# A change to a kernel

A Trainium2 kernel in raw Bass. Each change is traced through the code before it is run; then its result is given, and at the end why.

## The inputs

From the reference program:

~~~python
kernel_name = 'mk_xattn_ffn_d1_seqx_r4_b34ea5'
~~~

The reference program's inputs, by name, type and shape:

~~~text
x: float32 [8, 256, 256]
ctx_1024: float32 [8, 77, 256]
L0_xattn_ln_gamma: float32 [256]
L0_xattn_ln_beta: float32 [256]
L0_xattn_w_q: float32 [256, 1024]
L0_xattn_w_kv: float32 [256, 2048]
L0_xattn_w_out: float32 [1024, 256]
L0_xattn_b_out: float32 [256]
L0_xattn_gate: float32 [1]
L0_ffn_w_gate: int32 [768, 256]
L0_ffn_w_up: int32 [768, 256]
L0_ffn_w_down: int32 [256, 768]
~~~

## The kernel

This version passes the check below. Parts that the changes do not touch are left out, as marked.

~~~python
from contextlib import ExitStack
import concourse.bass as bass
from concourse import mybir
F32 = mybir.dt.float32
F32R = mybir.dt.float32r
I32 = mybir.dt.int32
ACT = mybir.ActivationFunctionType
ALU = mybir.AluOpType
AXIS_X = mybir.AxisListType.X
P = 128
BANK = 512
HEADS = 16
EPS = 1e-5
RSQRT_SEED = 0x5F3759DF
HOISTED = 2
MISC_BANKS = (6, 7, 3)
SCORE_BANKS = (0, 1, 2)
LAST_BANKS = (4, 5, 7, 6, 0, 1)
LAST_X1T_BANKS = (0, 2)
LAST_DOWN_BANKS = (2, 3)
FORMER_DOWN_BANK = 1
PE_ORDER = "T0 S2 T1 X1T S3 V0 XT G0 G1 G2 T2 G3 S0 T3 G4 G5 V1 S1 O0 O1 D0 D1".split()
DVE_ORDER = "LN1 M2 LN Z2 X1 M3 O0 H0 Z3 H1 H2 M0 H3 H4 O1 Z0 H5 M1 R0 Z1 R1 AG Y0 Y1".split()
# ... lines 24 to 30 stand in the diff
PE_IN_PIECES = "D0.7 D1.7".split()
ACT_END = ("E3.7 t0.7 t1.7 t2.7 h0.7 C2.7 t3.7 h1.7 C3.7 h2.7 t4.7 h3.7 O1.7 h4.7 xa t5.7 xb h5.7 "
           "t0.8 t1.8 h0.8 t2.8 h1.8 t3.8 h2.8 t4.8 h3.8 t5.8 h4.8 h5.8").split()
DVE_END = ("Z3.7 H0.7 H1.7 H2.7 H3.7 H4.7 O1.7 R0.7 na0 na1 na2 na3 na4 na5 na6 na7 na8 na9 na10 na11 R1.7 nb0 nb1 la nb2 nb3 "
           "nb4 nb5 nb6 nb7 nb8 nb9 nb10 nb11 lb xa H5.7 xb H0.8 Y0.7 H1.8 Y1.7 H2.8 H3.8 H4.8 H5.8 Y0.8 Y1.8").split()
POOL_END = "P3.7 h0.7 h1.7 B.7 h2.7 h3.7 h4.7 h5.7 h0.8 h1.8 h2.8 h3.8 h4.8 h5.8".split()
PE_START = "v0 XT v1 v2 v3 S0 v4 FL S1 v5 v6 v7 v8 v9".split()
ACT_START = "Ta X v0 v1 v2 v3 Tb v4 E0 v5 TG E1 v6 v7 v8 v9".split()
DVE_START = "LN B0 B1 B2 BC M0 BR s4 M1 Z0 Z1 s5 s6 s7 BI".split()
POOL_START = "XS F0 F1 F2 VZ Ta X Tb RZ P0 P1".split()
ACT_TS = "1 3 5 6 8 10 12 13 15".split()
STATS_AFTER = "k2 w0 w1 k3 k4 w2 t2 t3".split()
# ... lines 43 to 49 stand in the diff
def xattn_ffn_kernel(nc, x, ctx_in, ln_gamma, ln_beta, w_q, w_kv, w_out, b_out, gate,
                     w_gate, w_up, w_down, out):
    B, S, D = x.shape
    K = ctx_in.shape[1]
    INNER = w_q.shape[1]
    DH = INNER // HEADS
    HID = w_gate.shape[0]
    DC = D // P
    NT = S // P
    IC = INNER // P
    FC = HID // P
    HK = HEADS * K
    HG = HEADS // 2
    HB = HG // 2
    CR = B * K
    RC = (CR + P - 1) // P
    HALF = B // 2
    HC = HALF * K
    SCALE = DH ** -0.5
    NU = 2 * NT
    GK = HG * K
    BK = HB * K
    Q = NT * P
    WP = 4
    WK_AT = (0, 1, 2, 4, 6, IC)
# ... lines 75 to 77 left out
    HALVES = 2
    HR = HG // HALVES
    NEW = K - KEYS_WHOLE
    ROOMS = 2
    NEXT = HALVES * K
    assert KEYS_WHOLE + NEW == K
    V_LOADS = HALVES + HG
    assert HALVES * KEYS_WHOLE == P and 0 < HR * NEW <= KEYS_WHOLE
    assert HB * K <= BANK and DC == 2 and NT == 2 and 2 * DH == P and RC == VS + 1 and K <= P
# ... lines 87 to 91 left out
    with whole:
        def sem(name):
            return whole.enter_context(nc.semaphore(name))
        def sb(name, shape, dt=F32, where=whole):
            return where.enter_context(nc.sbuf_tensor(name, shape, dt))
# ... lines 97 to 100 left out
        ident = sb("ident", [P, P])
# ... lines 102 to 127 left out
        with parts_in:
            ctx_raw = sb("ctx_raw", [P, RC, D], where=parts_in)
            wk_raw = sb("wk_raw", [P, DC, INNER], where=parts_in)
            wk_hi = sb("wk_hi", [P, DC, INNER], F32R, where=parts_in)
            wk_lo = sb("wk_lo", [P, DC, INNER], F32R, where=parts_in)
            wq_raw = sb("wq_raw", [P, DC, INNER], where=parts_in)
        t_all = sb("t_all", [P, DC, B, HK])
        with before_loop:
# ... lines 136 to 141 left out
            wd_raw = sb("wd_raw", [P, DC, HID], where=before_loop)
            ct_hi = sb("ct_hi", [P, DC, CR], F32R, where=before_loop)
            ct_lo = sb("ct_lo", [P, DC, CR], F32R, where=before_loop)
# ... lines 145 to 152 left out
        v_whole = sb("v_whole", [P, 2, HR * DH])
        v_rest = sb("v_rest", [P, 2, HR * DH])
# ... lines 155 to 157 left out
        pt = sb("pt", [P, HR + 1, Q])
        rest = sb("rest", [P, ROOMS, P])
        sb("pt_gap", [P, (HG - HR - 1) * Q - ROOMS * P])
# ... lines 161 to 167 left out
        x1_hat = sb("x1_hat", [P, NT, D])
# ... lines 169 to 174 left out
        tanh_g = sb("tanh_g", [P, 2, Q])
# ... lines 176 to 181 left out
        spare = sb("spare", [P, 1])
        ps = whole.enter_context(nc.psum_tensor("ps", [P, 8, BANK], F32))
        ps_p = ps[:, 4:6, :]
        s_in = {n: sem(f"in_{n}") for n in "wq wv wo wg wu wd small".split()}
        s_ctx = [sem("in_ctx_first"), sem("in_ctx_rest")]
        s_wk = [sem(f"in_wk_{i}") for i in range(WP)]
        s_xs = [sem(f"x_for_stats_{i}") for i in range(4)]
        s_vrow = [sem(f"v_rows_{r}_stored") for r in range(RC)]
        s_ident0, s_ident = sem("ident_zeroed"), sem("ident_ready")
# ... lines 191 to 196 stand in the diff
        s_large = [sem(f"largest_of_{n}") for n in ("wg", "wu", "wd")]
        s_row, s_rows = sem("largest_of_a_partition"), sem("largest_of_partitions_transposed")
        s_flag = sem("inexact_flag_step")
        s_wf = [sem(f"{n}_in_place") for n in ("wg", "wu", "wd")]
        s_tgate, s_bias = sem("tanh_gate_ready"), sem("bias_ready")
        s_stat, s_aggr, s_ln = sem("x_stats_done"), sem("x_aggr_done"), sem("x_norm_step")
        xln_in, xres_in, v_in, y_out = sem("xln_in"), sem("xres_in"), sem("v_in"), sem("y_out")
        scores_done, pv_done = sem("scores_done"), sem("pv_done")
        pt_done, pt_rest_done = sem("pt_done"), sem("pt_rest_done")
        v_zeroed, rest_zeroed = sem("v_rest_zeroed"), sem("rest_zeroed")
        xt_done, x2t_done, gu_done = sem("xt_done"), sem("x2t_done"), sem("gu_done")
        down_done, proj_done = sem("down_done"), sem("proj_done")
        max_done, sub_done, sum_done, rec_done = sem("max_done"), sem("sub_done"), sem("sum_done"), sem("rec_done")
        olo_done, x2lo_done, gated, hid_done = sem("olo_done"), sem("x2lo_done"), sem("gated"), sem("hid_done")
        x1_done, stat_done, ln_step, x1hat_done = sem("x1_done"), sem("stat_done"), sem("ln_step"), sem("x1hat_done")
        aggr_done, spare_cleared = sem("aggr_done"), sem("spare_cleared")
        consts_set = sem("consts_set")
        xhat_done, y_done = sem("xhat_done"), sem("y_done")
        exp_done, ohi_done = sem("exp_done"), sem("ohi_done")
        pt_copied, pt_rest_copied = sem("pt_copied"), sem("pt_rest_copied")
        thi_done, tanh_done, hhi_done = sem("thi_done"), sem("tanh_done"), sem("hhi_done")
        x2hi_done, xn_done, xnhi_done = sem("x2hi_done"), sem("xn_done"), sem("xnhi_done")
        probs_done, rest_done = sem("probs_whole_done"), sem("probs_rest_done")
        tlo_done, hlo_done = sem("tlo_done"), sem("hlo_done")
        xres_biased, xnlo_done = sem("xres_biased"), sem("xnlo_done")
        shared = [n for n in PE_ORDER if n in ("X1T", "XT", "G0", "G1", "G2", "G3", "G4", "G5", "D0", "D1", "O0", "O1")]
        bank = {n: MISC_BANKS[i % len(MISC_BANKS)] for i, n in enumerate(shared)}
        def last_user(b, name):
            at = shared.index(name) - len(MISC_BANKS)
            while at >= 0:
                n, k = shared[at], int(shared[at][1]) if shared[at][1].isdigit() else 0
# ... lines 228 to 231 left out
                if isinstance(b, int) and b == 0 and n in stand_in:
                    m = stand_in[n]
                    return (s_act, by_act[m]) if m in by_act else (s_dve, by_dve[m])
# ... lines 235 to 241 left out
                at -= len(MISC_BANKS)
# ... lines 243 to 247 left out
        jobs = [("ctx", r) for r in range(RC)]
        for step in "k0 k1 k2 w0 w1 k3 k4 w2 w3 k5 k6 k7".split():
            jobs += [("k" if step[0] == "k" else "wq", int(step[1:]))]
        jobs += [("t", i, n, c) for i in range(IC) for n in range(2) for c in range(DC)]
        first_t, last_t = jobs.index(("t", 0, 0, 0)), len(jobs) - 1
        first_v = len(jobs)
        jobs += [("v", r, n) for r in range(RC) for n in range(2)]
        last_v = len(jobs) - 1
        first_f = len(jobs)
        stand_in = {n: first_f + i for i, n in enumerate(m for m in PE_ORDER if m == "X1T" or m[0] in "GD")}
        copied_at = {"X1" if n == "X1T" else ("H" if n[0] == "G" else "Y") + n[1]: m for n, m in stand_in.items()}
        jobs += [(w, f) for w in ("wg", "wu", "wd") for f in range(FC // 2)]
        other = MISC_BANKS[0]
        def banks_of(n):
            j = jobs[n]
# ... lines 263 to 269 stand in the diff
            if j[0] == "t":
                at = 2 * ((n - first_t) % 4)
                return [at, at + 1]
            if j[0] == "v":
                at = V_BANKS[n - first_v]
                return [other if at is None else at]
            return [bank[{m: n for n, m in stand_in.items()}[n]]]
        def job_of(token):
            if token[0] == "v":
                return first_v + int(token[1:])
# ... lines 280 to 286 left out
        by_act = {n: i + 1 for i, n in enumerate(act_jobs)}
        by_dve = {n: i + 1 for i, n in enumerate(dve_jobs)}
        holder, before = {}, []
        for n in range(len(jobs)):
            before.append(sorted({holder[k] for k in banks_of(n) if k in holder}))
            holder.update({k: n for k in banks_of(n)})
        def evacuated(eng, n):
            if n in by_act:
                eng.wait_ge(s_act, by_act[n])
            if n in by_dve:
                eng.wait_ge(s_dve, by_dve[n])
# ... lines 298 to 307 left out
        def tanh_of(b, f):
            return t_all[:, 1, f, 0:Q] if last(b) else tanh_g[:, f % 2, :]
        def gate_up_psum(b, f):
            return ps[:, LAST_BANKS[f], :] if last(b) else ps[:, bank[f"G{f}"], :]
        def tile(t):
            return slice(t * P, (t + 1) * P)
        def down_psum(b, t):
            if last(b):
                return ps[:, LAST_DOWN_BANKS[t], 0:D]
            return ps[:, FORMER_DOWN_BANK if b == B - 1 and t == 0 else bank[f"D{t}"], 0:D]
        def x1t_psum(t):
            return ps[:, LAST_X1T_BANKS[t], 0:DC * P].rearrange("p (c q) -> p c q", c=DC)
        def rows(r):
            return min(P, CR - r * P)
        def psum_of(n):
            j, b = jobs[n], banks_of(n)[0]
            if j[0] == "ctx":
                return ps[:, b, 0:DC * P].rearrange("p (c r) -> p c r", c=DC)[:, :, 0:rows(j[1])]
            if j[0] == "v":
                return ps[0:rows(j[1]), b, :]
            if j[0] == "k":
                return ps[:, b:b + 2, 0:HC]
            if j[0] == "t":
                return ps[:, b:b + 2, 0:HC].rearrange("p e (b k) -> p e b k", k=K)
            return ps[:, b, :].rearrange("p (c r) -> p c r", c=2)
        def v_slot(r):
            return r if r < VS else VS - 2
        def target(n):
            j = jobs[n]
# ... lines 337 to 346 left out
        def parts(n):
            j = jobs[n]
            if j[0] == "ctx":
                cols = slice(j[1] * P, j[1] * P + rows(j[1]))
                return [(psum_of(n), ct_hi[:, :, cols], ct_lo[:, :, cols])]
# ... lines 352 to 354 left out
            pairs = slice(2 * j[1], 2 * j[1] + 2)
# ... lines 356 to 366 left out
        def start(order, stages):
            for name in order:
# ... lines 369 to 371 left out
                elif part == "next":
# ... lines 373 to 375 left out
        def finish(order, stages):
            for token in order:
                name, _, b = token.partition(".")
                part, fn, *args = stages[name]
                if b:
                    fn(int(b), *args)
                else:
                    fn(*args)
# ... lines 384 to 398 left out
        def first_round(order, stages):
            body(order, stages, 0, ffn=False)
        def other_rounds(order, stages, later=()):
            for b in range(1, B - 1):
                body(order, stages, b)
            body(order, stages, B - 1, nxt=False, later=later)
        block = whole.enter_context(nc.Block())
        @block.sync
        def _(sp):
            def weights_in_place(i):
# ... lines 409 to 412 left out
                for f in range(FC // 2):
                    evacuated(sp, first_f + i * FC // 2 + f)
                sp.dma_start((wg, wu, wd)[i][:].bitcast(F32), (wg_t, wu_t, wd_t)[i][:]).then_inc(s_wf[i], 16)
            def load_res(b):
                if isinstance(b, int) and b == 0:
                    sp.wait_ge(s_job, last_v + 1)
# ... lines 419 to 435 left out
            def load_v_whole(n):
                if isinstance(n, int) and n == 1:
                    weights_in_place(0)
                    weights_in_place(1)
                    for s in s_vrow:
                        sp.wait_ge(s, 16)
                if isinstance(n, int) and n == 0:
                    sp.wait_ge(v_zeroed, 1)
                wait(sp, pv_done, 2 * n)
                v_rows = v_scratch.rearrange("(b k) n -> b k n", k=K)[n]
                whole_keys = (slice(NEW, K), slice(0, KEYS_WHOLE))
                for r in range(HALVES):
# ... lines 448 to 458 stand in the diff
                load_v_whole(n)
                for r in range(HALVES):
                    load_v_rest(n, r)
            w_kv_rows = w_kv.rearrange("(c p) n -> p c n", p=P)
            whole_rows = ctx_rows[0:(RC - 1) * P, :].rearrange("(r p) d -> p r d", p=P)
            sp.dma_start(ctx_raw[:, 0:CTX_FIRST, :], whole_rows[:, 0:CTX_FIRST, :]).then_inc(s_ctx[0], 16)
            for i in range(WP):
                cols = slice(i * INNER // WP, (i + 1) * INNER // WP)
                sp.dma_start(wk_raw[:, :, cols], w_kv_rows[:, :, cols]).then_inc(s_wk[i], 16)
                if i == 0:
                    sp.dma_start(ctx_raw[:, CTX_FIRST:RC - 1, :], whole_rows[:, CTX_FIRST:RC - 1, :]).then_inc(s_ctx[1], 16)
                    sp.dma_start(ctx_raw[0:rows(RC - 1), RC - 1, :], ctx_rows[(RC - 1) * P:CR, :]).then_inc(s_ctx[1], 16)
# ... lines 471 to 485 left out
            sp.dma_start(bias[:], b_out.rearrange("(a n) -> a n", a=1).to_broadcast([P, D])).then_inc(s_in["small"], 16)
            for b in range(5, B):
                sp.wait_ge(s_stat, NT * (b - 3))
                load_room(b)
            sp.wait_ge(s_job, last_t + 1)
            out_rows = w_out.rearrange("(g n e r d) m -> e g r d n m", g=2, e=2, r=HALVES, d=DH)
            def load_wo(*which):
                for i in which:
                    for e in range(2):
# ... lines 495 to 513 stand in the diff
            first_round(SP_ORDER, stages)
            other_rounds(SP_ORDER, stages)
            body(SP_ORDER, stages, B, now=False, nxt=False)
            sp.wait_ge(y_out, 16 * (B - 1 + NT))
# ... lines 518 to 523 stand in the diff
                for m in before[n]:
                    evacuated(pe, m)
                if n >= first_f:
                    claim(0, {m: s for s, m in stand_in.items()}[n])
                    pe.wait_ge(xn_done, DC)
                o = psum_of(n)
                if kind == "ctx":
                    m = rows(j[1])
                    if j[1] in (0, CTX_FIRST):
                        pe.wait_ge(*((s_ctx[0], 16) if j[1] == 0 else (s_ctx[1], 32)))
                    for c in range(DC):
# ... lines 535 to 551 stand in the diff
                    for a in range(2):
                        i = 2 * j[1] + a
                        for c in range(DC):
                            ins = nc.tensor.transpose(o[:, a, c * P:(c + 1) * P],
                                                      wq_raw[:, c, i * P:(i + 1) * P], ident[:])
                if kind == "t":
                    i, half, c = j[1:]
                    if half == 0 and c == 0:
                        evacuated(pe, jobs.index(("k", i)))
                        evacuated(pe, jobs.index(("wq", i // 2)))
                    cols = slice(half * HC, (half + 1) * HC)
                    ws = slice(c * P, (c + 1) * P)
                    terms = ((wqt_hi, kt_hi), (wqt_lo, kt_hi), (wqt_hi, kt_lo))
                    for at, (w, k) in enumerate(terms):
                        for e in range(2):
                            ds = slice(e * DH, (e + 1) * DH)
                            ins = mm(ps[:, banks_of(n)[e], 0:HC], w[ds, i, ws], k[ds, i, cols],
                                     start=at == 0, stop=at == len(terms) - 1)
                if kind == "v":
                    if n == first_v:
                        pe.wait_ge(s_wvl, 1)
                    cols = slice(j[2] * BANK, (j[2] + 1) * BANK)
                    rs = slice(j[1] * P, j[1] * P + rows(j[1]))
                    for c in range(DC):
                        mm(o, ct_hi[:, c, rs], wv_hi[:, c, cols], start=c == 0, stop=False)
                        mm(o, ct_hi[:, c, rs], wv_lo[:, c, cols], start=False, stop=False)
                        ins = mm(o, ct_lo[:, c, rs], wv_hi[:, c, cols], start=False, stop=c == DC - 1)
                if kind in ("wg", "wu", "wd"):
# ... lines 580 to 584 left out
                    for a in range(2):
                        for c in range(2):
                            if kind == "wd":
                                f = 2 * j[1] + a
                                ins = nc.tensor.transpose(o[:, a, c * P:(c + 1) * P],
                                                          wd_raw[:, c, f * P:(f + 1) * P], ident[:])
                            else:
                                raw = wg_raw if kind == "wg" else wu_raw
                                ins = nc.tensor.transpose(o[:, c, a * P:(a + 1) * P],
                                                          raw[:, 2 * j[1] + a, c * P:(c + 1) * P], ident[:])
# ... lines 595 to 611 stand in the diff
                user = last_user(b, name)
                if user:
                    pe.wait_ge(*user)
            def scores(b, u):
                g, t = divmod(u, NT)
                if u == 0:
                    pe.wait_ge(xnhi_done, b + 1)
                if t == 0:
                    pe.wait_ge(thi_done, 2 * b + g + 1)
                if isinstance(b, int) and b == 0 and u == 1:
                    evacuated(pe, first_v + V_BANKS.index(SCORE_BANKS[2]))
                qs = slice(t * P, (t + 1) * P)
                for r in range(2):
                    o = ps[:, score_bank(b, u, r), 0:BK]
                    wait(pe, sub_done, 2 * NU * b + 2 * u + r + 1 - len(SCORE_BANKS))
                    cols = slice((g * HG + r * HB) * K, (g * HG + (r + 1) * HB) * K)
                    for c in range(DC):
                        mm(o, xn_hi[:, c, qs], t_hi[:, c, cols], start=c == 0, stop=False)
                    if t == 0 and r == 0:
                        pe.wait_ge(tlo_done, 2 * b + g + 1)
                    for c in range(DC):
                        mm(o, xn_hi[:, c, qs], t_lo[:, c, cols], start=False, stop=False)
                    if u == 0 and r == 0:
                        pe.wait_ge(xnlo_done, b + 1)
                    for c in range(DC):
                        ins = mm(o, xn_lo[:, c, qs], t_hi[:, c, cols], start=False, stop=c == DC - 1)
                    ins.then_inc(scores_done, 1)
            def transpose_probs(b, g, t):
                u = NT * g + t
                pe.wait_ge(probs_done, NU * b + u + 1)
                if isinstance(b, int) and b == 0 and u == 0:
                    for at in (4, 5):
                        evacuated(pe, last_v - V_BANKS[::-1].index(at))
# ... lines 645 to 648 left out
                for j in range(HR):
                    ins = nc.tensor.transpose(ps_p[:, 0, j * P:(j + 1) * P], probs[:, u, j * NEXT + NEW:j * NEXT + NEW + P], ident[:])
                ins.then_inc(pt_done, 1)
                pe.wait_ge(rest_done, NU * b + u + 1)
                nc.tensor.transpose(ps_p[:, 1, t * P:(t + 1) * P], rest[:, (NU * b + u) % ROOMS, :], ident[:]).then_inc(pt_rest_done, 1)
            def values(b, g):
# ... lines 655 to 658 left out
                for pair in range(2):
                    for keys in (v_whole, v_rest):
                        for e in range(2):
                            j = 2 * pair + e
                            at = j if keys is v_whole else HR
                            for r in range(HALVES):
                                half = slice(r * KEYS_WHOLE, r * KEYS_WHOLE + (KEYS_WHOLE if keys is v_whole else HR * NEW))
                                ins = mm(ps_p[e * DH:(e + 1) * DH, r, pair * Q:(pair + 1) * Q],
                                         keys[half, g, j * DH:(j + 1) * DH], pt[half, at, :],
                                         start=keys is v_whole, stop=keys is v_rest)
                ins.then_inc(pv_done, 1)
            def transpose_x(n):
                pe.wait_ge(xhat_done, NT * (n + 1))
                if isinstance(n, int) and n == 0:
                    evacuated(pe, last_t)
# ... lines 674 to 676 left out
                for c in range(DC):
                    for t in range(NT):
                        ins = nc.tensor.transpose(ps[:, bank["XT"], c * Q + t * P:c * Q + (t + 1) * P],
                                                  x_hat[:, t, c * P:(c + 1) * P], ident[:])
                ins.then_inc(xt_done, 1)
            def transpose_x1(b):
                pe.wait_ge(x1hat_done, NT * b)
                for c in range(DC):
                    for t in range(NT):
                        ins = nc.tensor.transpose(ps[:, bank["X1T"], c * Q + t * P:c * Q + (t + 1) * P],
                                                  x1_hat[:, t, c * P:(c + 1) * P], ident[:])
                ins.then_inc(x2t_done, 1)
            def transpose_x1_tile(t):
# ... lines 690 to 692 left out
                for c in range(DC):
                    ins = nc.tensor.transpose(x1t_psum(t)[:, c, :], x1_hat[:, t, c * P:(c + 1) * P], ident[:])
                ins.then_inc(x2t_done, 1)
            def whole(ap, general):
                return ap.bitcast(F32) if general else ap
            def gate_up(b, f, general):
# ... lines 699 to 703 left out
                fs = slice(f * P, (f + 1) * P)
                o = gate_up_psum(b, f)
                for w, at in ((wg, 0), (wu, Q)):
                    for x2 in (x2_hi, x2_lo):
                        if f == 0 and at == 0 and x2 is x2_lo:
                            pe.wait_ge(x2lo_done, b)
                        for c in range(DC):
                            ins = mm(o[:, at:at + Q], whole(w[:, c, fs], general), whole(x2[:, c, :], general),
                                     start=x2 is x2_hi and c == 0, stop=x2 is x2_lo and c == DC - 1)
                ins.then_inc(gu_done, 1)
            def gate_up_last(f, general):
# ... lines 715 to 718 left out
                if LAST_BANKS[f] == bank["O1"]:
# ... lines 720 to 722 left out
                fs = slice(f * P, (f + 1) * P)
                o = gate_up_psum(B, f)
                for w, at in ((wg, 0), (wu, Q)):
                    for x2 in (x2_hi, x2_lo):
                        if f == 0 and w is wg and x2 is x2_lo:
                            pe.wait_ge(x2lo_done, B + 1)
                        for c in range(DC):
                            ins = mm(o[:, at:at + Q], whole(w[:, c, fs], general), whole(x2[:, c, :], general),
                                     start=x2 is x2_hi and c == 0, stop=x2 is x2_lo and c == DC - 1)
                ins.then_inc(gu_done, 1)
            def down_piece(b, t, first, end, general):
# ... lines 734 to 738 left out
                ts = slice(t * P, (t + 1) * P)
                for f in range(first, end):
                    if t == 0:
                        pe.wait_ge(hhi_done, FC * (b - 1) + f + 1)
                    mm(o, whole(h_hi[:, f, ts], general), whole(wd[:, f, :], general), start=f == 0, stop=False)
                    if t == 0:
                        pe.wait_ge(hlo_done, FC * (b - 1) + f + 1)
                    ins = mm(o, whole(h_lo[:, f, ts], general), whole(wd[:, f, :], general), start=False, stop=f == FC - 1)
                if end == FC:
                    ins.then_inc(down_done, 1)
            def down(b, t, general):
# ... lines 750 to 752 left out
                o = ps[:, bank[f"D{t}"], 0:D]
                ts = slice(t * P, (t + 1) * P)
                for f in range(FC):
                    if t == 0:
                        pe.wait_ge(hhi_done, FC * (b - 1) + f + 1)
                    mm(o, whole(h_hi[:, f, ts], general), whole(wd[:, f, :], general), start=f == 0, stop=False)
                    if t == 0:
                        pe.wait_ge(hlo_done, FC * (b - 1) + f + 1)
                    ins = mm(o, whole(h_lo[:, f, ts], general), whole(wd[:, f, :], general), start=False, stop=f == FC - 1)
                ins.then_inc(down_done, 1)
            def project(b, t):
# ... lines 764 to 766 left out
                o = ps[:, bank[f"O{t}"], 0:D]
                ts = slice(t * P, (t + 1) * P)
                for i in range(IC):
                    if t == 0 and i % 2 == 0:
                        pe.wait_ge(ohi_done, NU * b + i // 2 + 1)
                    mm(o, o_hi[:, i, ts], wo_hi[:, i, :], start=i == 0, stop=False)
                    mm(o, o_hi[:, i, ts], wo_lo[:, i, :], start=False, stop=False)
                    if t == 0 and i % 2 == 0:
                        pe.wait_ge(olo_done, NU * b + i // 2 + 1)
                    ins = mm(o, o_lo[:, i, ts], wo_hi[:, i, :], start=False, stop=i == IC - 1)
                ins.then_inc(proj_done, 1)
            def stages_of(general):
                stages = {"X1T": ("ffn", transpose_x1), "XT": ("next", transpose_x)}
                for u in range(NU):
                    stages[f"S{u}"] = ("next" if u < HOISTED else "now", scores, u)
                    stages[f"T{u}"] = ("now", transpose_probs, u // NT, u % NT)
                for t in range(NT):
                    stages[f"V{t}"] = ("now", values, t)
                    stages[f"D{t}"] = ("ffn", down, t, general)
                    stages[f"O{t}"] = ("now", project, t)
                for f in range(FC):
                    stages[f"G{f}"] = ("ffn", gate_up, f, general)
                stages["job"], stages["fill"] = job, lambda name: job(stand_in[name])
                for t in range(NT):
                    stages["x" + "ab"[t]] = ("start", transpose_x1_tile, t)
                    stages[f"p{t}"] = ("start", down_piece, B - 1, t, 0, FC - 1, general)
                    stages[f"q{t}"] = ("start", down_piece, B - 1, t, FC - 1, FC, general)
                    stages[f"d{t}"] = ("start", down_piece, B, t, 0, FC - 1, general)
                    stages[f"e{t}"] = ("start", down_piece, B, t, FC - 1, FC, general)
                for f in range(FC):
                    stages[f"g{f}"] = ("start", gate_up_last, f, general)
                stages["FL"] = ("start", transpose_largest)
                return stages
# ... lines 800 to 813 stand in the diff
                act.wait_ge(s_job, n + 1)
                if n < first_t:
                    for part in parts(n):
                        ins = nc.scalar.copy(part[1], part[0])
                    ins.then_inc(s_act, 1)
                else:
                    if jobs[n][0] == "v" and jobs[n][1] == VS:
                        act.wait_ge(s_vrow[v_slot(VS)], 16)
                    nc.scalar.copy(target(n), psum_of(n)).then_inc(s_act, 1)
            def wk_part(i):
                cols = slice(WK_AT[i] * P, WK_AT[i + 1] * P)
                act.wait_ge(s_wk[WK_AT[i] * WP // IC], 16)
                nc.scalar.copy(wk_hi[:, :, cols], wk_raw[:, :, cols]).then_inc(s_wkh, 1)
            def wout_hi():
                act.wait_ge(s_in["wo"], 16 * 4 * HALVES)
# ... lines 829 to 842 stand in the diff
            def exponentials(b, u):
                act.wait_ge(sub_done, 2 * (NU * b + u + 1))
                nc.scalar.activation(probs[:, u, :], probs[:, u, :], ACT.Exp, scale=SCALE).then_inc(exp_done, 1)
            def copy_pt(b, g, t):
                u = NT * g + t
                act.wait_ge(pt_done, NU * b + u + 1)
                if t == 0:
                    wait(act, pv_done, 2 * b + g)
                    if isinstance(b, int) and b == 0 and g == 0:
                        for row in range(RC):
                            if v_slot(row) < 2:
                                act.wait_ge(s_vrow[row], 16)
                nc.scalar.copy(pt[:, 0:HR, t * P:(t + 1) * P],
                               ps_p[:, 0, :].rearrange("k (j q) -> k j q", j=HR)).then_inc(pt_copied, 1)
                if t == NT - 1:
                    act.wait_ge(pt_rest_done, NU * b + u + 1)
                    nc.scalar.copy(pt[:, HR, :], ps_p[:, 1, 0:Q]).then_inc(pt_rest_copied, 1)
            def copy_o(b, g):
                act.wait_ge(pv_done, 2 * b + g + 1)
                for i in range(2):
                    n = 2 * g + i
                    if n == 0:
                        wait(act, proj_done, NT * b)
                        if isinstance(b, int) and b == 0:
                            for row in range(RC):
# ... lines 868 to 871 left out
            def split_t(n, g):
                if isinstance(n, int) and n == 0:
                    act.wait_ge(s_job, last_t + 1)
                    act.wait_ge(s_dve, max(by_dve[m] for m in by_dve if m <= last_t))
                    act.wait_ge(s_act, max(by_act[m] for m in by_act if m <= last_t))
# ... lines 877 to 881 left out
            def affine_x(n):
# ... lines 883 to 888 left out
                for c in range(DC):
                    nc.scalar.activation(xn[:, c, :], ps[:, bank["XT"], c * Q:(c + 1) * Q], ACT.Identity,
# ... lines 891 to 895 left out
            def split_x2(b):
                act.wait_ge(x2t_done, b)
                nc.scalar.copy(x2_hi[:], ps[:, bank["X1T"], :].rearrange("p (c q) -> p c q", c=DC)).then_inc(x2hi_done, 1)
# ... lines 899 to 912 left out
            stages = {"X1": ("ffn", split_x2), "X": ("next", affine_x),
                      "Ta": ("next", split_t, 0), "Tb": ("next", split_t, 1)}
# ... lines 915 to 924 left out
            stages["job"], stages["WO"], stages["TG"] = copy, ("first", wout_hi), ("start", tanh_of_gate)
# ... lines 926 to 929 left out
            first_round(ACT_FIRST, stages)
            other_rounds(ACT_ORDER, stages, ACT_END)
            finish(ACT_END, stages)
        @block.gpsimd
        def _(pool):
            nc.gpsimd.memset(ident[:], 0.0).then_inc(s_ident0, 1)
            pool.wait_ge(s_ident0, 1)
            nc.gpsimd.affine_select(out=ident[:], in_=ident[:], compare_op=ALU.not_equal, fill=1.0,
# ... lines 938 to 940 left out
            for i in range(len(WK_AT) - 1):
                cols = slice(WK_AT[i] * P, WK_AT[i + 1] * P)
                pool.wait_ge(s_wkh, i + 1)
                nc.gpsimd.tensor_tensor(wk_lo[:, :, cols], wk_raw[:, :, cols], wk_hi[:, :, cols].bitcast(F32),
                                        ALU.subtract).then_inc(s_wkl, 1)
# ... lines 946 to 950 left out
            def step(ins):
                steps[0] += 1
                ins.then_inc(s_ln, 1)
                if steps[0] % X_STEPS > 0:
                    pool.wait_ge(s_ln, steps[0])
            def x_scales(first, end):
                pool.wait_ge(consts_set, 3)
                pool.wait_ge(s_aggr, NT * end)
                at = slice(NT * first, NT * end)
                step(nc.gpsimd.tensor_copy(mean1[:, at], mv1[:, at, 0]))
                step(nc.gpsimd.tensor_scalar(var1[:, at], mv1[:, at, 1], 1.0 + EPS, EPS * EPS, ALU.mult, ALU.add))
                rsqrt(step, rstd1[:, at], var1[:, at], half1[:, at], tmp1[:, at])
# ... lines 963 to 970 left out
            def zero_rest():
                pool.wait_ge(s_job, last_t + 1)
                nc.gpsimd.memset(v_rest[:], 0.0).then_inc(v_zeroed, 1)
            def zero_ends():
                for row in range(RC):
# ... lines 976 to 978 left out
            def normalise(b, u):
# ... lines 980 to 984 left out
                nc.gpsimd.tensor_tensor(whole, whole, scale.to_broadcast([P, HR, HALVES, KEYS_WHOLE]),
# ... lines 986 to 989 left out
                at = probs[:, u, :]
                ends = bass.AP(at.tensor, at.offset, [at.ap[0], [NEXT, HR], [NEXT - NEW, HALVES], [1, NEW]])
                to = rest[:, n % ROOMS, :].rearrange("p (r k) -> p r k", r=HALVES)[:, :, 0:HR * NEW]
                nc.gpsimd.tensor_tensor(to.rearrange("p r (j k) -> p j r k", k=NEW), ends,
                                        scale.to_broadcast([P, HR, HALVES, NEW]), ALU.mult).then_inc(rest_done, 1)
            def split_t(n, g):
                pool.wait_ge(thi_done, 2 * n + g + 1)
                cols = slice(g * GK, (g + 1) * GK)
                nc.gpsimd.tensor_tensor(t_lo[:, :, cols], t_all[:, :, n, cols], t_hi[:, :, cols].bitcast(F32),
# ... lines 999 to 1014 left out
            stages = {"Ta": ("next", split_t, 0), "Tb": ("next", split_t, 1), "B": ("now", bias_x),
                      "X": ("next", split_xn)}
            for u in range(NU):
                stages[f"P{u}"] = ("next" if u < HOISTED else "now", normalise, u)
            for f in range(FC):
                stages[f"h{f}"] = ("ffn", split_h, f)
            stages["XS"], stages["XS2"] = ("start", x_scales, 0, FIRST_X), ("first", x_scales, FIRST_X, B)
            stages["WO"] = ("first", wout_lo)
            stages["VZ"], stages["RZ"] = ("start", zero_rest), ("start", zero_ends)
            for i in range(3):
                stages[f"F{i}"] = ("start", to_float, i)
            start(POOL_START, stages)
            first_round(POOL_FIRST, stages)
            other_rounds(POOL_ORDER, stages, POOL_END)
# ... lines 1029 to 1034 stand in the diff
                    dve.wait_ge(s_act, by_act[n])
                    for psum, hi, lo in parts(n):
                        ins = nc.vector.tensor_tensor(lo, psum, hi.bitcast(F32), ALU.subtract)
                    ins.then_inc(s_dve, 1)
                else:
                    nc.vector.tensor_copy(target(n), psum_of(n)).then_inc(s_dve, 1)
            def stat(i):
                b, t = i // NT, i % NT
                if b == 0:
                    dve.wait_ge(xln_in, 16)
# ... lines 1045 to 1066 left out
            def exactness():
                dve.wait_ge(s_rows, 1)
                nc.vector.reduce_max(largest_of_all[:], ps[0:1, bank["XT"], 0:P], AXIS_X).then_inc(s_flag, 1)
                dve.wait_ge(s_flag, 1)
                nc.vector.tensor_scalar(inexact[:], largest_of_all[:], EXACT, None, ALU.is_gt).then_inc(s_flag, 1)
            for n in dve_jobs:
                if n < first_v:
                    copy(n)
                    name = jobs[n][0][0] + str(jobs[n][1]) if n < first_t else f"t{dve_jobs.index(n) - first_t}"
                    if name in STATS_AFTER:
                        stat(STATS_AFTER.index(name))
            def maxima(b, u):
                half = 2 * (NU * b + u)
                psum = [ps[:, score_bank(b, u, r), 0:BK].rearrange("p (h k) -> p h k", k=K) for r in range(2)]
                heads = [slice(r * HB, (r + 1) * HB) for r in range(2)]
                for r in range(2):
# ... lines 1083 to 1085 left out
                    nc.vector.reduce_max(top[:, u, heads[r]], psum[r], AXIS_X).then_inc(max_done, 1)
                if b > 0:
                    dve.wait_ge(rest_done, NU * (b - 1) + u + 1)
                for r in range(2):
                    dve.wait_ge(max_done, half + r + 1)
                    nc.vector.tensor_tensor(
                        probs[:, u, r * BK:(r + 1) * BK].rearrange("p (h k) -> p h k", k=K), psum[r],
                        top[:, u, heads[r]].unsqueeze(2).to_broadcast([P, HB, K]),
# ... lines 1094 to 1111 left out
            def split_x2(b):
                dve.wait_ge(x2hi_done, b)
                nc.vector.tensor_tensor(x2_lo[:], ps[:, bank["X1T"], :].rearrange("p (c q) -> p c q", c=DC),
# ... lines 1115 to 1125 left out
            def normalise_x(n):
# ... lines 1127 to 1131 left out
                for t in range(NT):
                    col = NT * n + t
                    at = slice(col, col + 1) if isinstance(n, int) else bass.ds(col, 1)
                    nc.vector.tensor_scalar(x_hat[:, t, :], x_ln[:, t, :], mean1[:, at], rstd1[:, at],
# ... lines 1136 to 1140 left out
            def residual(b, t):
# ... lines 1142 to 1145 left out
                nc.vector.scalar_tensor_tensor(x1, ps[:, bank[f"O{t}"], 0:D], tgate[:, 0:1], x1,
# ... lines 1147 to 1157 left out
            def norm_scale(b):
                dve.wait_ge(aggr_done, NT * (b + 1))
                done = [LN_STEPS * b]
                def step(ins):
                    done[0] += 1
                    ins.then_inc(ln_step, 1)
                    if done[0] < LN_STEPS * (b + 1):
                        dve.wait_ge(ln_step, done[0])
                step(nc.vector.tensor_scalar(var_eps[:], mv[:, :, 1], EPS, None, ALU.add))
                step(nc.vector.tensor_scalar(rstd[:].bitcast(I32), var_eps[:].bitcast(I32), -0.5, RSQRT_SEED,
                                             ALU.mult, ALU.add))
                for i in range(3):
                    step(nc.vector.tensor_tensor(tmp[:], rstd[:], rstd[:], ALU.mult))
                    step(nc.vector.scalar_tensor_tensor(tmp[:], tmp[:], -0.5, var_eps[:], ALU.mult, ALU.mult))
                    step(nc.vector.scalar_tensor_tensor(rstd[:], tmp[:], 1.5, rstd[:], ALU.add, ALU.mult))
# ... lines 1173 to 1178 stand in the diff
            def scale_step_tile(t, i):
                col = slice(t, t + 1)
                done = LN_STEPS * (B - 1 + t)
                if i == 0:
                    dve.wait_ge(stat_done, NT * (B - 1) + t + 1)
                    nc.vector.bn_aggr(mv[:, t, :], stats[:, t, :]).then_inc(aggr_done, 1)
                    return
                if i == 1:
                    dve.wait_ge(aggr_done, NT * (B - 1) + t + 1)
                    nc.vector.tensor_scalar(var_eps[:, col], mv[:, col, 1], EPS, None, ALU.add).then_inc(ln_step, 1)
# ... lines 1189 to 1193 left out
                elif i % 3 == 0:
                    nc.vector.tensor_tensor(tmp[:, col], rstd[:, col], rstd[:, col], ALU.mult).then_inc(ln_step, 1)
                elif i % 3 == 1:
# ... lines 1197 to 1235 left out
            first_round(DVE_ORDER, stages)
            other_rounds(DVE_ORDER, stages, DVE_END)
            finish(DVE_END, stages)
# ... lines 1239 to 1255 left out
~~~

## The check

Each version is built for the chip and then run in the instruction-level simulator with its race detector on. The run must end, and the outputs must be finite and agree with the reference within bounds. A version can fail by a data race, a semaphore race, a deadlock, NaN or inf, wrong values, a read of memory that it has not written, or a refusal by the build. The simulator fills memory that was never written with NaN and refuses most reads of bytes that still belong to an earlier tile.

## Change 1, to the kernel above

~~~diff
--- before.py
+++ after.py
@@ -24,7 +24,7 @@
 ACT_ORDER = "Ta C0 C1 E2 X1 O0 X WO t0 t1 E3 t2 h0 C2 Tb t3 h1 C3 h2 t4 E0 h3 O1 h4 t5 h5 E1".split()
 POOL_ORDER = "P2 Ta X h0 P3 B WO h1 h2 h3 h4 Tb P0 h5 P1 XS2".split()
 SP_ORDER = "RES V LN WD OUT".split()
-ACT_FIRST = "Ta C0 C1 E2 O0 X E3 C2 WO C3 Tb E0 O1 Y0 Y1 E1".split()
+ACT_FIRST = "Ta C0 C1 E2 O0 X E3 C2 WO C3 Tb E0 O1 E1 Y0 Y1".split()
 POOL_FIRST = "P2 Ta X P3 WO B Tb P0 P1 XS2".split()
 ACT_FILLS = "Y0 Y1".split()
 PE_END = "O0.7 O1.7 G5.7 p0 p1 xa xb g0 q0 q1 g1 g2 g3 g4 g5 d0 d1 e0 e1".split()
@@ -43,7 +43,7 @@
 V_BANKS = (4, 5, None, 2, 3, 4, 5, 4, 3, None)
 FIRST_X = 4
 CTX_FIRST = 3
-WARM_UP = (8, 2)
+WARM_UP = 9
 EXACT = 4096.0
 KEYS_WHOLE = 64
 QUANT = 1.0 / 127.0
@@ -191,6 +191,7 @@
         s_job = sem("job_done")
         s_act, s_dve = sem("job_copied_by_act"), sem("job_copied_by_dve")
         s_wkh, s_wkl = sem("wk_hi_ready"), sem("wk_lo_ready")
+        s_warm = sem("warm_up_ready")
         s_wvh, s_wvl = sem("wv_hi_ready"), sem("wv_lo_ready")
         s_woh, s_wol = sem("wo_hi_ready"), sem("wo_lo_ready")
         s_float = [sem(f"{n}_made_float") for n in ("wg", "wu", "wd")]
@@ -263,7 +264,7 @@
             if j[0] == "ctx":
                 return [j[1]]
             if j[0] == "k":
-                at = 2 * ((j[1] + 1) % 3)
+                at = 2 * ((j[1] + 1) % 3) if j[1] > 0 else 6
                 return [at, at + 1]
             if j[0] == "wq":
                 return [6 + j[1] % 2]
@@ -448,11 +449,11 @@
                     half = slice(r * KEYS_WHOLE, (r + 1) * KEYS_WHOLE)
                     sp.dma_start(v_whole[half].rearrange("k g (j d) -> k (g j) d", d=DH),
                                  v_rows[whole_keys[r]].rearrange("k (h r d) -> k r h d", r=HALVES, d=DH)[:, r]).then_inc(v_in, 16)
-            def load_v_rest(n, r):
+            def load_v_rest(n, r, heads=range(HR)):
                 v_rows = v_scratch.rearrange("(b k) n -> b k n", k=K)[n]
                 by_head = v_rows.rearrange("k (g j r d) -> k r j g d", g=2, r=HALVES, d=DH)
                 rest_keys = (slice(0, NEW), slice(KEYS_WHOLE, K))
-                for j in range(HR):
+                for j in heads:
                     first = r * KEYS_WHOLE + j * NEW
                     sp.dma_start(v_rest[first:first + NEW, :, j * DH:(j + 1) * DH], by_head[rest_keys[r], r, j]).then_inc(v_in, 16)
             def load_v(n):
@@ -495,19 +496,20 @@
                         sp.dma_start(wo_raw[e * DH:(e + 1) * DH, 2 * i:2 * i + 2, :],
                                      out_rows[e, i // HALVES, i % HALVES]).then_inc(s_in["wo"], 16)
             load_ln(1)
-            load_wo(0, 1)
+            load_wo(0, 1, 2)
             for r in range(RC):
                 for n in range(2):
                     evacuated(sp, first_v + 2 * r + n)
                 sp.dma_start(v_scratch[r * P:r * P + rows(r), :],
                              v_out[0:rows(r), v_slot(r), :]).then_inc(s_vrow[r], 16)
-                if r < 2:
-                    load_wo(2 + r)
+                if r == 0:
+                    load_wo(3)
                 if r == 1:
                     sp.wait_ge(s_vrow[0], 16)
                     load_v_whole(0)
-                    load_v_rest(0, 0)
+                    load_v_rest(0, 0, range(HR - 2))
                 if r == 3:
+                    load_v_rest(0, 0, range(HR - 2, HR))
                     load_v_rest(0, 1)
             stages = {"RES": ("now", load_res), "LN": ("next", lambda n: load_ln(n + 1)), "WD": ("first", weights_in_place, 2),
                       "OUT": ("ffn", store), "V": ("next", load_v)}
@@ -518,6 +520,25 @@
         @block.tensor
         def _(pe):
             mm = nc.tensor.matmul
+            def first_keys(o, ws):
+                pe.wait_ge(s_wkh, 1)
+                for n2 in range(2):
+                    cols = slice(n2 * HC, (n2 + 1) * HC)
+                    rows_read = (HC - 1) // P if n2 == 0 else RC - 1
+                    pe.wait_ge(s_act, by_act[rows_read])
+                    for c in range(DC):
+                        mm(o[:, n2, :], wk_hi[:, c, ws], ct_hi[:, c, cols], start=c == 0, stop=False)
+                    if n2 == 0:
+                        pe.wait_ge(s_wkl, 1)
+                    for c in range(DC):
+                        mm(o[:, n2, :], wk_lo[:, c, ws], ct_hi[:, c, cols], start=False, stop=False)
+            def last_of_first_keys(o, ws):
+                for n2 in range(2):
+                    cols = slice(n2 * HC, (n2 + 1) * HC)
+                    pe.wait_ge(s_dve, by_dve[(HC - 1) // P if n2 == 0 else RC - 1])
+                    for c in range(DC):
+                        ins = mm(o[:, n2, :], wk_hi[:, c, ws], ct_lo[:, c, cols], start=False, stop=c == DC - 1)
+                return ins
             def job(n):
                 j = jobs[n]
                 kind = j[0]
@@ -535,17 +556,19 @@
                         ins = nc.tensor.transpose(o[:, c, :], ctx_raw[0:m, j[1], c * P:(c + 1) * P], ident[0:m, 0:m])
                 if kind == "k":
                     i = j[1]
-                    if i in WK_AT:
+                    ws = slice(i * P, (i + 1) * P)
+                    if i == 0:
+                        first_keys(o, ws)
+                    elif i in WK_AT:
                         pe.wait_ge(s_wkl, WK_AT.index(i) + 1)
-                    ws = slice(i * P, (i + 1) * P)
-                    for n2 in range(2):
+                    for n2 in range(2) if i > 0 else ():
                         cols = slice(n2 * HC, (n2 + 1) * HC)
-                        if i == 0:
-                            evacuated(pe, (HC - 1) // P if n2 == 0 else RC - 1)
                         for c in range(DC):
                             mm(o[:, n2, :], wk_hi[:, c, ws], ct_hi[:, c, cols], start=c == 0, stop=False)
                             mm(o[:, n2, :], wk_hi[:, c, ws], ct_lo[:, c, cols], start=False, stop=False)
                             ins = mm(o[:, n2, :], wk_lo[:, c, ws], ct_hi[:, c, cols], start=False, stop=c == DC - 1)
+                    if i == 0:
+                        ins = last_of_first_keys(o, ws)
                 if kind == "wq":
                     if j[1] == 0:
                         pe.wait_ge(s_in["wq"], 16)
@@ -595,17 +618,16 @@
                 ins.then_inc(s_job, 1)
             def warm_up(at, times):
                 for _ in range(times):
-                    mm(ps[:, at, 0:P], ident[:], ident[:], start=True, stop=True)
+                    mm(ps[:, at, 0:P], tanh_g[:, 0, 0:P], tanh_g[:, 0, 0:P], start=True, stop=True)
             def transpose_largest():
                 pe.wait_ge(s_row, 1)
                 pe.wait_ge(xn_done, DC)
                 nc.tensor.transpose(ps[0:1, bank["XT"], 0:P], largest_row[:], ident[:]).then_inc(s_rows, 1)
+            pe.wait_ge(s_warm, 1)
+            warm_up(7, WARM_UP)
             pe.wait_ge(s_ident, 1)
-            warm_up(7, WARM_UP[0])
             for n in range(first_v):
                 job(n)
-                if n == RC - 1:
-                    warm_up(7, WARM_UP[1])
             def claim(b, name):
                 if isinstance(b, int) and b < 0:
                     return
@@ -800,14 +822,14 @@
             start(PE_START, stages_of(False))
             pe.wait_ge(s_flag, 2)
             inexact_here = pe.value_load(inexact[0:1, 0:1])
-            with pe.If(inexact_here > 0):
+            with pe.If(inexact_here < 1):
+                first_round(PE_ORDER, stages_of(False))
+                other_rounds(PE_ORDER, stages_of(False), PE_END + PE_IN_PIECES)
+                finish(PE_END, stages_of(False))
+            with pe.Else():
                 first_round(PE_ORDER, stages_of(True))
                 other_rounds(PE_ORDER, stages_of(True), PE_END + PE_IN_PIECES)
                 finish(PE_END, stages_of(True))
-            with pe.Else():
-                first_round(PE_ORDER, stages_of(False))
-                other_rounds(PE_ORDER, stages_of(False), PE_END + PE_IN_PIECES)
-                finish(PE_END, stages_of(False))
         @block.scalar
         def _(act):
             def copy(n):
@@ -829,14 +851,14 @@
                 act.wait_ge(s_job, last_v + 1)
                 nc.scalar.copy(wo_hi[:], wo_raw[:]).then_inc(s_woh, 1)
             for n in act_jobs:
+                if jobs[n][0] == "k" and jobs[n][1] < 3:
+                    wk_part(jobs[n][1] + 2)
                 if n < first_v:
                     copy(n)
                 if jobs[n] == ("ctx", 0):
                     wk_part(0)
-                if jobs[n] == ("ctx", CTX_FIRST - 1):
+                if jobs[n] == ("ctx", RC - 1):
                     wk_part(1)
-                if jobs[n][0] == "k" and jobs[n][1] < 3:
-                    wk_part(jobs[n][1] + 2)
             def tanh_of_gate():
                 act.wait_ge(s_in["small"], 64)
                 nc.scalar.activation(tgate[:], tgate[:], ACT.Tanh).then_inc(s_tgate, 1)
@@ -1029,6 +1051,7 @@
             finish(POOL_END, stages)
         @block.vector
         def _(dve):
+            nc.vector.memset(tanh_g[:, 0, 0:P], 0.0).then_inc(s_warm, 1)
             def copy(n):
                 dve.wait_ge(s_job, n + 1)
                 if n < first_t:
@@ -1173,6 +1196,8 @@
                 assert done[0] == LN_STEPS * (b + 1)
             def normalise_x1(b):
                 dve.wait_ge(ln_step, LN_STEPS * (b + 1))
+                if b == 0:
+                    dve.wait_ge(s_job, len(jobs))
                 for t in range(NT):
                     nc.vector.tensor_scalar(x1_hat[:, t, :], residual_of(b)[:, t, :], mv[:, t, 0:1], rstd[:, t:t + 1],
                                             ALU.subtract, ALU.mult).then_inc(x1hat_done, 1)
~~~

### Trace

1. The hunks, in order.
 - `ACT_FIRST`: E1 moves ahead of Y0 Y1.
 - `WARM_UP`: becomes the single count 9.
 - `s_warm`: a new semaphore.
 - `banks_of`: k0 moves from banks 2, 3 to banks 6, 7.
 - `load_v_rest`: gains `heads`; the batch 0 loads into `v_rest` are split.
 - `load_wo`: pieces 2 and 3 issue earlier.
 - `first_keys` / `last_of_first_keys`: k0's matmuls are reordered and wait on `s_wkh`, `s_wkl`, `s_act`, `s_dve`.
 - `warm_up`: reads `tanh_g[:, 0, 0:P]` instead of `ident`; the second burst goes.
 - The PE `If` and `Else` bodies swap under `inexact_here < 1`.
 - The ACT job loop moves `wk_part`.
 - DVE gains an opening memset of `tanh_g`, and `normalise_x1` gains a wait on `s_job` for b == 0.

2. Shapes. `HEADS = 16` gives HG 8, HB 4, HR 4, and IC is 8. The end orders reach `.8`, so B is 8. `V_BANKS` has 10 entries, so RC is 5. `HALVES * KEYS_WHOLE == P` holds, with K at most 80. CR lies in 513 to 640, and HC is half of it, 257 to 320. So `(HC - 1) // P` is 2 and `RC - 1` is 4.

3. Does k0 on banks 6, 7 meet another holder? The ctx jobs hold banks 0 to 4. k1 takes 4, 5, k2 takes 0, 1 and k3 takes 2, 3. `before` is recomputed from `holder`, so k3 now waits for ctx 2 and ctx 3. w0 on bank 6 and w1 on bank 7 both find k0 as holder, and `evacuated(pe, m)` waits for both of its copies. The only earlier use of bank 7 is the warm-up, also on PE, and the Trainium skill says matmuls complete in program order. No unordered bank access results.

4. Do k0's accumulations survive the split? `first_keys` opens bank 6 with `start=c == 0`, adds `wk_lo`, opens bank 7, and then `last_of_first_keys` adds the `ct_lo` terms and stops. Two groups are open at once, but in different banks, and the Trainium skill limits the clearing by a first matmul to its own bank. Each bank gets 2 + 2 + 2 matmuls: hi·hi, lo·hi and hi·lo, the same products as before. `ins` is the last matmul of bank 7, so `s_job` follows all twelve.

5. Are k0's operands ready? `wk_hi` is covered by `s_wkh >= 1`, part 0. `wk_lo` is covered by `s_wkl >= 1` before its first use. `ct_hi` rows 0 to 2 are covered by `by_act[2]`, the rest by `by_act[4]`; each engine's job semaphore climbs in its job order. `ct_lo` is covered by the `by_dve` waits. k1 reads every `ct` column behind these same waits and takes `s_wkl >= 2` through the `elif`. Closed.

6. Does moving `wk_part` stall? The order stays 0 (after ctx 0), 1 (after ctx 4), 2, 3, 4 (before copying k0, k1, k2). Each waits only for its DMA: indices 0, 0, 1, 2, 3 of `s_wk`. k2 needs part 2, k4 part 3, k6 part 4. Part 2 precedes ACT's wait for k0, so no cycle forms. The pool loop's numbering `s_wkh, i + 1` still matches.

7. The warm-up operand. DVE's first instruction writes `tanh_g[:, 0, 0:P]` and increments `s_warm`; PE waits for 1, then multiplies zeros into bank 7. The operand is fp32 in SBUF, legal for both engines, and initialised. `pe.wait_ge(s_ident, 1)` still precedes the first transpose.

8. `tanh_g` is allocated after `with before_loop:` closes, so its bytes may be shared with a setup buffer. Could such a writer race the memset? `ct_hi`, `ct_lo` and every buffer filled from a job are written after a PE job, itself after `s_warm` and the warm-up in PE order. Pool's writes after the `s_wkh` loop also come behind ACT's ctx copy. A raw weight filled directly by DMA would have no such order. The sizes on the omitted lines that decide the offset are not printed. `tanh_g` follows `v_whole`, `v_rest`, `pt`, `rest`, the gap, `x1_hat` and omitted tensors, while `wd_raw` stands before `ct_hi`. No printed line establishes an overlap with a DMA target.

9. The later real writes to `tanh_g` come from ACT's tanh in the FFN stage, behind `gu_done` from PE, long after the warm-up reads. The memset is ordered before them through `s_warm` and PE.

10. The loads. `load_wo(0, 1, 2)` plus `load_wo(3)` is 4 pieces of 2 DMAs, total 128, which meets `16 * 4 * HALVES`. `v_rest` for batch 0: heads 0, 1 at r == 1 and heads 2, 3 at r == 3, r = 0 half; then all four of the other half. The total is 2 whole + 8 rest = 10 = `V_LOADS`. Batch 0's keys are v_scratch rows below 80, all in row tile 0, whose `s_vrow[0]` was awaited. The zeroing is covered by `v_zeroed` in `load_v_whole(0)`, earlier on SP.

11. The branch. `inexact` comes from `is_gt`, giving 0 or 1 (or the bits of 1.0), so `< 1` is exactly the complement of `> 0`. The bodies carry `False` for exact and `True` otherwise, as before.

12. Can E1 ahead of Y0 deadlock? E1 needs DVE's M1, and M1 needs S1. On PE, S1 stands before O0, O1, D0, D1. M1 stands before R0 on DVE and before Y0, Y1. Nothing on the path to M1 needs an ACT Y copy. D1's bank was last O0's, waiting for R0, which follows M1. PE's O0 needs ACT's O1, which still precedes E1. The chain runs forward.

13. What order did the old place of E1 provide? After Y1, E1 certified that the last fill job had run, so DVE and Pool work behind E1 came after PE's reads of the raw weights. Now `x1_hat`, written at LN1 of round 1, would lose that. The added `dve.wait_ge(s_job, len(jobs))` restores it: one incrementer, final value, hence all PE reads done. PE reaches the last job D1 after R0 only, which precedes this wait on DVE, so it does not hang.

14. Other writers that relied on it: Pool's P1 writes `probs` and `rest`, regions already rewritten in round 0. ACT's round 1 writes follow Y1 on its own queue. SP's WD waits for every wd copy before later SP work. `x2_lo` and `h_lo` follow PE's x2t and gate-up, after D1. No exposed write is found in the printed lines.

15. Forecast. No hang, count or value fault was found. The riskiest access is the opening memset of `tanh_g` over possibly shared bytes. `pe.wait_ge(s_warm, 1)` orders all job-derived writers behind it; the direct-DMA case rests on omitted sizes. The lost order of E1 is closed by the `s_job` wait. A pass is expected, with a data race as the remaining danger.

Verdict before the run: it passes the check (chance of passing: 79 in 100).

### Result

The version passed the check. It also gave the right result on a Trainium2 chip.

## Why change 1 passed

A near version failed with a data race:

~~~text
RaceCondition: Single-core race (core 0)
WRITE(x1_hat) without proper synchronization with prior op READ(wd_raw) which is PE instruction #593, but this WRITE is only synchronized with PE instructions through #592.
Prior Instruction I-1063 :  PE Matmult wait:S[xn_done]>=2 out=[dt.float32@ps_set+3584:[[4096, 128], [1, 128]]] in=[dt.float32@ident_set:[[128, 128], [1, 128]], dt.float32@wd_raw_set+256:[[1536, 128], [1, 128]]] start_tensor_calc=True stop_tensor_calc=True is_transpose=True tile_size=(128, 128) tile_position=(0, 0) 
[cut]
~~~

From that version to this one:

~~~diff
--- before.py
+++ after.py
@@ -1197,4 +1197,6 @@
             def normalise_x1(b):
                 dve.wait_ge(ln_step, LN_STEPS * (b + 1))
+                if b == 0:
+                    dve.wait_ge(s_job, len(jobs))
                 for t in range(NT):
                     nc.vector.tensor_scalar(x1_hat[:, t, :], residual_of(b)[:, t, :], mv[:, t, 0:1], rstd[:, t:t + 1],
~~~

The riskiest place is `x1_hat`. The message names `wd_raw` as the earlier read of the same bytes, so the two tensors share memory. PE still reads `wd_raw` in the jobs that stand in for G5, D0 and D1.

The near version lacks only `dve.wait_ge(s_job, len(jobs))`. There the DVE write of `x1_hat` was covered through PE #592 but not #593. Instruction #593 writes ps+3584, bank 7, and reads `wd_raw`+256. That is the first transpose of `("wd", 1)`, run in place of D0. #592 is likely the last matmul of O1, which R1 awaits.

Before the change, E1 stood after Y0 and Y1 in `ACT_FIRST`. Z1 on DVE, whose lines are left out and which is taken to wait for E1, therefore also followed the copies of the D0 and D1 jobs. Moving E1 forward removed that order.

The new wait restores it. Only PE's `job` raises `s_job`, so `len(jobs)` means that every fill job, `("wd", 2)` included, has read its operands. No cycle arises: PE's D1 follows R0, which precedes the wait on DVE.

The rule comes from the message and the code: a write needs an ordering with every earlier read of those bytes, here by a semaphore.

The trace in hindsight. The forecast was right. Step 13 decided it: it saw that E1 after Y1 had carried the order, and that the `s_job` wait restores it for `x1_hat`. The near version's message confirms the sharing with `wd_raw`, which step 13 inferred without printed offsets.

Recounted and agreeing: 10 loads of V, 128 for `wo`, `s_wk` indices 0, 0, 1, 2, 3, and twelve matmuls in k0.

Step 8 rested on left-out sizes; the run settles in the simulator that the `tanh_g` memset meets no unordered writer. Step 15 ranked that memset as the riskiest access, where the near version broke at `x1_hat`. Step 6 rested on the left-out `act_jobs`.

To carry over. When a stage moves earlier on one engine's queue, list which later writes on other engines took their order from its old place, and check that every overlaid buffer written there still waits for the last reader of the bytes beneath it.
